# A change to a kernel

A Trainium2 kernel in raw Bass. Each change is traced through the code before it is run; then its result is given, and at the end why.

## The inputs

From the reference program:

~~~python
kernel_name = 'mk_recurrent_d1_jaxref_r8_0afde5'
~~~

The reference program's inputs, by name, type and shape:

~~~text
L0_attn_x: float32 [32, 256, 128]
L0_attn_ln1_w: float32 [128]
L0_attn_ln1_b: float32 [128]
L0_attn_ln2_w: float32 [128]
L0_attn_ln2_b: float32 [128]
L0_attn_time_decay: float32 [128]
L0_attn_time_first: float32 [128]
L0_attn_tmk: float32 [128]
L0_attn_tmv: float32 [128]
L0_attn_tmr: float32 [128]
L0_attn_att_kw: float32 [128, 128]
L0_attn_att_vw: float32 [128, 128]
L0_attn_att_rw: float32 [128, 128]
L0_attn_att_ow: float32 [128, 128]
L0_attn_f_tmk: float32 [128]
L0_attn_f_tmr: float32 [128]
L0_attn_f_kw: float32 [512, 128]
L0_attn_f_rw: float32 [128, 128]
L0_attn_f_vw: float32 [128, 512]
L0_ffn_gate_w: float32 [8, 128]
L0_ffn_shared_gate: float32 [256, 128]
L0_ffn_shared_up: float32 [256, 128]
L0_ffn_shared_down: float32 [128, 256]
L0_ffn_r_gate: float32 [8, 256, 128]
L0_ffn_r_up: float32 [8, 256, 128]
L0_ffn_r_down: float32 [8, 128, 256]
~~~

## The kernel

This version passes the check below. Parts that the changes do not touch are left out, as marked.

~~~python
import concourse.bass as bass
from concourse import mybir
from contextlib import ExitStack
BATCH, SEQ, CH = 32, 256, 128
TOKENS = BATCH * SEQ
P = 128
CHUNK = 512
BPC = CHUNK // SEQ
TPC = CHUNK // P
CHUNKS = TOKENS // CHUNK
TILES = TOKENS // P
FFN = 512
FQ = FFN // P
EXPERTS = 8
EF = 256
EQ = EF // P
GROUP = 4
GT = GROUP * TPC
XTILES = TILES + EXPERTS - 1
XROW = CH + 4
EXW = 2 * EF + EQ * CH
NOWHERE = 1 << 20
EPS = 1e-5
NEG = -1e38
NXS, NEW, NXH, NHX, AHEAD = 12, 5, 8, 3, 4
(V_G1, V_B1, V_G2, V_B2, V_DECAY, V_FIRST, V_TMK, V_TMV, V_TMR, V_FTMK, V_FTMR, V_W) = range(12)
# ... lines 27 to 59 stand in the diff
    f32, i32 = mybir.dt.float32, mybir.dt.int32
    ALU, ACT, AX = mybir.AluOpType, mybir.ActivationFunctionType, mybir.AxisListType
    xs_dram = nc.dram_tensor("tokens_by_expert", [XTILES * P, XROW], f32, kind="Internal").ap()
    routed_dram = nc.dram_tensor("routed_out", [TOKENS, CH], f32, kind="Internal").ap()
    ctx = ExitStack()
    with ctx:
        def sb(name, width, dt=f32):
            return ctx.enter_context(nc.sbuf_tensor(name, [P, width], dt))
        def sem(name):
            return ctx.enter_context(nc.semaphore(name))
        def bank(name):
            return ctx.enter_context(nc.psum_tensor(name, [P, CHUNK], f32))
        XN = sb("xn", TILES * XROW)
        XT = sb("xt", TOKENS)
        VEC = sb("vectors", 12)
        CST = sb("consts", NCST)
        ATT = sb("att", 5 * CH)
        FKW = sb("fkw", FFN)
        FVW = sb("fvw", FQ * CH)
        GW = sb("gw", EXPERTS)
        SUP = sb("sup", 2 * EF)
        SDN = sb("sdn", EQ * CH)
        PAD = sb("pad_row", XROW)
        R2 = sb("r2", TILES)
        POS = sb("pos", TILES, i32)
        ET = sb("expert_of_tile", 80, i32)
        NH = sb("minus_half", TILES)
# ... lines 87 to 94 stand in the diff
        XK, XV, XR = sb("xk", CHUNK), sb("xv", CHUNK), sb("xr", CHUNK)
# ... lines 96 to 102 left out
        X2, Z2 = sb("x2", CHUNK), sb("z2", CHUNK)
        BS2, MV2, SM2 = sb("x2_bs", TPC * 6), sb("x2_mv", TPC * 2), sb("x2_sm", 3 * TPC)
        H2 = sb("h2", BPC * (SEQ + 1))
        D2, XK2, XR2 = sb("d2", CHUNK), sb("xk2", CHUNK), sb("xr2", CHUNK)
# ... lines 107 to 127 stand in the diff
        s_pad = sem("pad_row_made")
        s_init = sem("constants_made")
        s_tok = sem("token_numbers_written")
        s_half = sem("output_weights_halved")
# ... lines 132 to 144 stand in the diff
        s_tt, s_tr = sem("tanh_d"), sem("tanh_r")
# ... lines 146 to 154 left out
        s_kv, s_u, s_s = sem("kv"), sem("u"), sem("s")
        s_sg, s_tg, s_su, s_hs = sem("sh_gate"), sem("sh_silu"), sem("sh_up"), sem("sh_h")
        s_sd, s_sh = sem("sh_down"), sem("sh_out")
        s_xs = [sem(f"xs_loaded{u}") for u in range(NXS)]
        s_ew = [sem(f"expert_weights_loaded{u}") for u in range(NEW)]
        s_xsc, s_bx, s_xh = sem("xs_scaled"), sem("x_transposed_and_down"), sem("xh_copied")
        s_gu, s_px, s_hx, s_dn = sem("gate_up"), sem("x_gated"), sem("x_h"), sem("x_down")
        s_yo = [sem(f"y_scattered{u}") for u in range(NXH)]
# ... lines 163 to 168 stand in the diff
            return VEC[:, n:n + 1]
        def tiles(ap):
            return ap.rearrange("p (j c) -> p j c", j=TPC)
# ... lines 172 to 179 left out
        def part(t, c, w):
            return t[:, c * w:(c + 1) * w]
        rows_of_xn = XN[:, :].rearrange("p (n c) -> p n c", c=XROW)
        def xn(c):
# ... lines 184 to 189 stand in the diff
        def rows(dram, c):
            return dram[c * CHUNK:(c + 1) * CHUNK, :].rearrange("(j p) c -> p j c", p=P)
        RT_CHOSEN = 4 * (CHUNKS // GROUP)
        RT_COUNTED = RT_CHOSEN + EXPERTS + 1
        RT_PLACED = RT_COUNTED + 12
# ... lines 195 to 202 stand in the diff
            else:
                eng.wait_ge(s_dn, t - 3)
        block = ctx.enter_context(nc.Block())
        def settle(eng):
            eng.sem_inc(s_settled, 1)
        @block.sync
        def _(sp):
            def load_x(c):
# ... lines 211 to 224 stand in the diff
                    sp.wait_ge(s_yo[m % NXH], 16 * (sent(m) + 1))
                sp.dma_start(XS[n % NXS][:, :], xs_dram[n * P:(n + 1) * P, :]).then_inc(s_xs[n % NXS], 16)
            def load_weights(n):
                if n >= NEW:
                    sp.wait_ge(s_dn, n - NEW + 1)
# ... lines 230 to 235 stand in the diff
                sp.wait_ge(s_sct[c], 16 * TPC)
            for n in range(NEW + AHEAD):
                load_rows(n)
            for n in range(NEW, XTILES):
# ... lines 240 to 298 stand in the diff
                if c > 0:
                    pe.wait_ge(s_d, c)
                for j in range(TPC):
                    last = nc.tensor.transpose(part(BK, j, P), part(Z1, j, P), ident)
                last.then_inc(s_z1t, 1)
            def key_value(c):
                pe.wait_ge(s_mix, 3 * c + 1)
                nc.tensor.matmul(BK[:, :], part(ATT, 0, CH), XK[:, :], start=True, stop=True).then_inc(s_k, 1)
# ... lines 307 to 314 stand in the diff
                if c > 1:
# ... lines 316 to 330 stand in the diff
            def z2_transpose(c):
# ... lines 332 to 350 left out
            def ffn_value(c):
                if c > 0:
                    pe.wait_ge(s_u, c)
                for q in range(FQ):
                    pe.wait_ge((s_kk, s_kd)[q % 2], 2 * c + 1 + q // 2)
                    for j in range(TPC):
                        last = nc.tensor.matmul(part(BO, j, CH), KK[:, q * CHUNK + j * P:q * CHUNK + (j + 1) * P],
                                                part(FVW, q, CH), start=(q + j == 0), stop=(q + j == FQ + TPC - 2))
# ... lines 359 to 395 stand in the diff
                    if n >= 2:
                        pe.wait_ge(s_hx, n - 1)
# ... lines 398 to 409 left out
                if n >= 2:
                    pe.wait_ge(s_hx, n - 1)
                    w, h = EW[(n - 2) % NEW], HX[(n - 2) % NHX]
                    for q in range(EQ):
# ... lines 414 to 427 stand in the diff
                    attention_out(i - 1)
                if P1:
                    z1_transpose(i + 1)
# ... lines 431 to 438 stand in the diff
                    z2_transpose(i - 1)
# ... lines 440 to 453 left out
                    receptance(i + 1)
# ... lines 455 to 472 stand in the diff
            for dst, src, s in ((VEC[:, 0:NVEC], vecs, s_w), (CST[:, :], cst, s_w), (GW[:, :], gate_w, s_w),
                                (ATT[:, :], att_w, s_wa), (SUP[:, :], sh_up, s_wa), (SDN[:, :], sh_dn, s_wa),
                                (FKW[:, :], f_kw, s_wa), (FVW[:, :], f_vw, s_wa)):
                act.dma_start(dst, src).then_inc(s, 16)
            def first_xn(c):
                act.wait_ge(s_nb, c + 1)
# ... lines 479 to 498 stand in the diff
                    act.wait_ge(s_mix, 3 * c)
                nc.scalar.activation(now(H1), batches(BK[:, :]), ACT.Identity, bias=vec(V_B1), scale=vec(V_G1))\
                  .then_inc(s_h1, 1)
# ... lines 502 to 542 left out
            def ffn_relu(c, q):
# ... lines 544 to 546 left out
                nc.scalar.activation(part(RK, q % 2, CHUNK), (FA, FB)[q % 2][:, :], ACT.Relu).then_inc(s_rk, 1)
            def ffn_square(c, q):
# ... lines 549 to 566 stand in the diff
                xs = XS[n % NXS]
                nc.scalar.activation(xs[:, 0:CH], xs[:, 0:CH], ACT.Identity, scale=xs[:, CH + 1:CH + 2])\
                  .then_inc(s_xsc, 1)
            def expert_slot(n):
# ... lines 571 to 581 left out
                if 0 <= n < XTILES:
                    act.wait_ge(s_gu, n + 1)
                    nc.scalar.activation(PX[n % 2][:, :], GU[n % 2][:, 0:EF], ACT.Silu).then_inc(s_px, 1)
                if 3 <= n + 4 < XTILES:
                    scale_rows(n + 4)
# ... lines 587 to 596 stand in the diff
                    elif kind == "E":
# ... lines 598 to 600 left out
            def step(i):
# ... lines 602 to 630 left out
                if C:
                    ffn_relu(i - 1, 2)
                    ffn_relu(i - 1, 3)
# ... lines 634 to 660 stand in the diff
        def _(pool):
            nc.gpsimd.memset(PAD[:, :], 0.0).then_inc(s_pad, 1)
            pool.wait_ge(s_pad, 1)
            nc.gpsimd.memset(PAD[:, CH:CH + 1].bitcast(i32), NOWHERE).then_inc(s_pad, 1)
# ... lines 665 to 670 left out
            pool.wait_ge(s_init, 4)
            def token_numbers():
                pool.wait_ge(s_w, 16 * 3)
                nc.gpsimd.tensor_copy(rows_of_xn[:, :, CH].bitcast(i32), CST[:, K_TOK:K_TOK + TILES]).then_inc(s_tok, 1)
# ... lines 675 to 696 stand in the diff
                    pool.wait_ge(s_mix, 3 * c)
# ... lines 698 to 723 left out
            def expert_slot(n):
                if n >= 2:
                    pool.wait_ge(s_xh, n + 3)
                    settle(pool)
                    nc.gpsimd.indirect_dma_start(
# ... lines 729 to 738 stand in the diff
                    scatter_rows(t)
            def step(i):
                C, T, P1 = 0 < i <= CHUNKS, i < CHUNKS, i + 1 < CHUNKS
                if C:
                    rstd_of_x2(i - 1)
                if P1:
# ... lines 745 to 769 stand in the diff
        def _(dve):
            def first_stats(c):
                dve.wait_ge(s_xi[c % 4], 16 * (c // 4 + 1))
                if c > 1:
# ... lines 774 to 784 stand in the diff
                ins.then_inc(s_rt, 1)
                dve.wait_ge(s_rt, done[0])
            E, J = EXPERTS, TILES
# ... lines 788 to 790 left out
            tot, before_me, counts, tiles_of, upto, base = rt[0], rt[1], rt[2], rt[3], rt[4], rt[5]
# ... lines 792 to 801 stand in the diff
                                             ALU.mult))
                link(nc.vector.tensor_reduce(POSF[:, a:b], cand, AX.X, ALU.max))
                nc.vector.tensor_tensor(oh_je, cand, POSF[:, a:b].unsqueeze(2).to_broadcast([P, GT, E]), ALU.is_equal)\
                  .then_inc(s_oh, 1)
            def routing_counts():
                dve.wait_ge(s_oh, CHUNKS // GROUP)
                for e in range(E):
                    link(nc.vector.tensor_tensor_scan(cum[:, e, :], CST[:, K_ONE:K_ONE + J], oh[:, e, :], 0.0,
                                                      ALU.mult, ALU.add))
# ... lines 811 to 818 stand in the diff
                link(nc.vector.tensor_tensor_scan(upto, CST[:, K_ONE:K_ONE + E], tiles_of, 0.0, ALU.mult, ALU.add))
                link(nc.vector.tensor_tensor(base, upto, tiles_of, ALU.subtract))
                link(nc.vector.tensor_scalar(base, base, float(P), -1.0, ALU.mult, ALU.add))
                link(nc.vector.tensor_tensor(base, base, before_me, ALU.add))
            def routing_rows():
                link(nc.vector.tensor_tensor(cum, cum, base.unsqueeze(2).to_broadcast([P, E, J]), ALU.add))
                link(nc.vector.tensor_tensor(cum, cum, oh, ALU.mult))
                link(nc.vector.tensor_reduce(POSF[:, :], CUM[:, :].rearrange("p (e j) -> p j e", e=E), AX.X, ALU.add))
                link(nc.vector.tensor_copy(POS[:, :], POSF[:, :]))
                X = 72
                last = CAND[0:1, 0:X * (E - 1)].rearrange("p (n e) -> p n e", e=E - 1)
                link(nc.vector.tensor_tensor(last, CST[0:1, K_TILE:K_TILE + X].unsqueeze(2).to_broadcast([1, X, E - 1]),
                                             upto[0:1, 0:E - 1].unsqueeze(1).to_broadcast([1, X, E - 1]), ALU.is_ge))
# ... lines 832 to 839 stand in the diff
                nc.vector.tensor_tensor(tiles(Z1[:, :]), xn(c), per_tile(part(R2, c, TPC)), ALU.mult)\
                  .then_inc(s_z1, 1)
# ... lines 842 to 916 left out
            def ffn_square(c, q):
# ... lines 918 to 921 left out
                nc.vector.tensor_tensor(part(KK, q, CHUNK), rk, rk, ALU.mult).then_inc(s_kd, 1)
            def make_s(c):
                dve.wait_ge(s_kv, c + 1)
# ... lines 925 to 939 stand in the diff
                    dve.wait_ge(s_px, n + 1)
                    if n >= NHX:
                        dve.wait_ge(s_dn, n - NHX + 1)
                    nc.vector.tensor_tensor(HX[n % NHX][:, :], PX[n % 2][:, :], GU[n % 2][:, EF:2 * EF], ALU.mult)\
                      .then_inc(s_hx, 1)
            def final_part(c):
# ... lines 946 to 965 stand in the diff
                    elif kind == "Z":
                        final_part(n)
            def step(i):
                C, T, P1 = 0 < i <= CHUNKS, i < CHUNKS, i + 1 < CHUNKS
# ... lines 970 to 992 stand in the diff
# ... lines 993 to 1005 left out
                if P1:
# ... lines 1007 to 1033 stand in the diff
    import numpy as np
# ... lines 1035 to 1075 left out
~~~

## The check

Each version is built for the chip and then run in the instruction-level simulator with its race detector on. The run must end, and the outputs must be finite and agree with the reference within bounds. A version can fail by a data race, a semaphore race, a deadlock, NaN or inf, wrong values, a read of memory that it has not written, or a refusal by the build. The simulator fills memory that was never written with NaN and refuses most reads of bytes that still belong to an earlier tile. The race detector takes semaphore waits and drains, with what follows from them, as order. Queue order serves between TensorE's matmuls and transposes, except in the row-tile case below; on another engine it does not order a compute instruction's write after an earlier compute instruction's read, whatever the distance. It also counts as data races, when nothing orders them, two engines on one PSUM bank and 32-partition quadrant, reads included; two matmuls from different row tiles of one tiling mode into one bank and quadrant; and two Pool instructions in which different Q7 cores both read or both write the same 16 partitions, the cores being counted from each operand's start partition. A wait on an engine's compute instruction covers its earlier compute instructions. Most reads of SBUF or PSUM bytes last written under another tensor's name are refused, padding included.

## Change 1, to the kernel above

~~~diff
--- before.py
+++ after.py
@@ -27,33 +27,40 @@
 NVEC = 11
 K_ID, K_TRI, K_ONE, K_E8, K_CAP, K_TILE, K_TOK = 0, 128, 256, 384, 392, 456, 536
 NCST = K_TOK + TILES
-EARLY, LATE = 14, 16
-E_STEP = 6
+FIRST = 4
+E_STEP, E_PLACE = 7, 4
+HELD = 3
+ADDED = 12
 def plan():
     steps = [[[] for _ in range(8)] for _ in range(CHUNKS + 2)]
-    shared = [("S", m, q) for m in range(EARLY) for q in range(2)] + [("D", EARLY - 1, 0)]
-    for k in range(8):
-        steps[0][k].append(shared.pop(0))
-    for i in range(1, E_STEP):
-        for k in (0, 2, 4, 6):
-            steps[i][k].append(shared.pop(0))
-    steps[E_STEP][0] += shared
+    def put(place, *item):
+        steps[place // 8][place % 8].append(item)
+    for c in range(FIRST, CHUNKS):
+        place = 2 * (c - FIRST)
+        for kind, lag in (("A", 0), ("B", 2), ("C", 3), ("G", 5)):
+            put(place + lag, kind, c)
+    for part, place in enumerate((4, 12, 20, 28, 29, 30, 31)):
+        put(place, "R", part)
+    shared = [("S", m, q) for m in range(CHUNKS) for q in range(2)] + [("D", CHUNKS - 1)]
+    del shared[:2]
+    for i in range(E_STEP):
+        for k in ((1, 4, 7) if i < 3 else (0, 2, 3, 5, 6)):
+            put(8 * i + k, *shared.pop(0))
+    for k, item in enumerate(shared):
+        put(8 * E_STEP + k, *item)
     slots = [("E", n) for n in range(-2, XTILES + 2)]
-    steps[E_STEP][0] += slots[:2]
+    first, places = 8 * E_STEP + E_PLACE, 8 * (CHUNKS - 1 - E_STEP) - E_PLACE
+    for slot in slots[:2]:
+        put(first, *slot)
     slots = slots[2:]
-    width = 9
     for n, slot in enumerate(slots):
-        place = n * 8 * width // len(slots)
-        steps[E_STEP + place // 8][place % 8].append(slot)
-    late = [("S", m, q) for m in range(EARLY, LATE) for q in range(2)] + [("D", LATE - 1, 0)]
-    for k, item in zip((0, 1, 2, 3, 4), late):
-        steps[CHUNKS][k].append(item)
-    for c in range(6):
-        steps[CHUNKS - 1][c + 2].append(("Z", c))
-    for c in range(6, CHUNKS - 3):
-        steps[CHUNKS][c - 6].append(("Z", c))
-    for c in range(CHUNKS - 3, CHUNKS + 1):
-        steps[CHUNKS + 1][0].append(("Z", c))
+        put(first + n * places // len(slots), *slot)
+    for c in range(7):
+        put(8 * (CHUNKS - 1) + 1 + c, "Z", c)
+    for c in range(7, 15):
+        put(8 * CHUNKS + c - 7, "Z", c)
+    put(8 * CHUNKS + 8, "Z", 15)
+    put(8 * CHUNKS + 9, "Z", 16)
     return steps
 PLAN = plan()
 def program(nc, x, vecs, cst, att_w, f_kw, f_vw, gate_w, sh_up, sh_dn, ex_w, out):
@@ -87,8 +94,9 @@
         XI = [sb(f"xi{u}", CHUNK) for u in range(4)]
         BS = [sb(f"bs{u}", TPC * 6) for u in range(2)]
         MV = sb("mv", TILES * 2)
-        NM, VE, RS, NB, V2 = (sb(n, TILES) for n in ("nm", "ve", "rs", "nb", "v2"))
-        MX, POSF = sb("mx", TILES), sb("posf", TILES)
+        VE, RS = sb("ve", 2 * TILES), sb("rs", 2 * TILES)
+        NM, NB, SD = (sb(n, TILES) for n in ("nm", "nb", "sd"))
+        MX, POSF, SC = sb("mx", TILES), sb("posf", TILES), sb("sc", TILES)
         RT = sb("rt", 8 * EXPERTS)
         Z1, D1 = sb("z1", CHUNK), sb("d1", CHUNK)
         H1 = sb("h1", BPC * (SEQ + 1))
@@ -107,21 +115,23 @@
         TF, UU = sb("tf", CHUNK), D2
         RK = sb("rk", 2 * CHUNK)
         KK = sb("kk", FQ * CHUNK)
-        CAND, OH, CUM = (KK[:, k * TILES * EXPERTS:(k + 1) * TILES * EXPERTS] for k in range(3))
         TG = [sb(f"tg{q}", CHUNK) for q in range(EQ)]
         HS = [sb(f"hs{u}", EQ * CHUNK) for u in range(2)]
         XS = [sb(f"xs{u}", XROW) for u in range(NXS)]
         EW = [sb(f"ew{u}", EXW) for u in range(NEW)]
-        XH = [sb(f"xh{u}", P + CH) for u in range(NXH)]
+        XHS = sb("xh", NXH * (P + CH))
+        XH = [XHS[:, u * (P + CH):(u + 1) * (P + CH)] for u in range(NXH)]
+        LG, CAND, OH, CUM = (XHS[:, k * TILES * EXPERTS:(k + 1) * TILES * EXPERTS] for k in range(4))
         PX = [sb(f"px{u}", EF) for u in range(2)]
         HX = [sb(f"hx{u}", EF) for u in range(NHX)]
+        SH = [EW[c][:, 0:CHUNK] for c in range(HELD)]
         RR = [EW[u][:, 0:CHUNK] for u in range(4)]
         BK, BV = bank("bank_k"), bank("bank_v")
         FA, FB = bank("bank_fa"), bank("bank_fb")
-        FBA = (FB, FA)
         BO = bank("bank_out")
         RING = [bank(f"bank_ring{u}") for u in range(3)]
         GU, BX = RING[0:2], RING[2]
+        SG, SU, BF = RING
         s_w = sem("vectors_constants_router_loaded")
         s_wa = sem("attention_and_shared_weights_loaded")
         s_fill = sem("xs_dram_filled")
@@ -132,13 +142,14 @@
         s_settled = sem("settled")
         s_xi = [sem(f"x_loaded{u}") for u in range(4)]
         s_bn, s_mv, s_nm, s_ve = sem("x_partial_stats"), sem("x_stats"), sem("x_minus_mean"), sem("x_var_eps")
-        s_rs, s_nb = sem("x_rstd"), sem("x_minus_mean_rstd")
+        s_rs, s_nb, s_ve2, s_sd = sem("x_rstd"), sem("x_minus_mean_rstd"), sem("xn_var_eps"), sem("x_std")
         s_xn, s_xnt, s_xt = sem("xn_made"), sem("xn_transposed"), sem("xt_made")
-        s_v2, s_r2 = sem("xn_variance"), sem("r2")
+        s_r2, s_lgc = sem("r2"), sem("logits_kept")
         s_w0, s_w1 = sem("decay_exp"), sem("decay_negated")
         s_lg, s_rt, s_oh, s_rm = sem("logits"), sem("routing_chain"), sem("routing_side_chain"), sem("routing_prefix")
         s_sc = sem("scores_made")
         s_sct = [sem(f"rows_of_chunk{c}_scattered") for c in range(CHUNKS)]
+        s_held = sem("held_results_moved")
         s_z1, s_z1t, s_h1, s_d1, s_mix = sem("z1"), sem("z1_transposed"), sem("h1"), sem("d1"), sem("mixed")
         s_k, s_v, s_r = sem("k"), sem("v"), sem("r")
         s_pp, s_a, s_b, s_d, s_e1, s_e2 = sem("running_max"), sem("a"), sem("b"), sem("d"), sem("e1"), sem("e2")
@@ -163,6 +174,7 @@
         s_fx = [sem(f"final_x_loaded{u}") for u in range(4)]
         s_fr_in = [sem(f"final_routed_loaded{u}") for u in range(4)]
         s_fy, s_fw, s_fv, s_fo = sem("final_y"), sem("final_silu"), sem("final_gated"), sem("final_out")
+        s_pre = sem("x_copied_to_out")
         s_out = [sem(f"out_stored{u}") for u in range(4)]
         ident = CST[:, K_ID:K_ID + P]
         def vec(n):
@@ -184,6 +196,8 @@
             return rows_of_xn[:, c * TPC:(c + 1) * TPC, 0:CH]
         def xn_tile(t):
             return XN[:, t * XROW:t * XROW + CH]
+        def halves(t, c):
+            return t[:, 2 * c * TPC:(2 * c + 1) * TPC], t[:, (2 * c + 1) * TPC:2 * (c + 1) * TPC]
         def stats(t, a, b):
             v = t[:, 2 * a:2 * b].rearrange("p (j s) -> p s j", s=2)
             return v[:, 0, :], v[:, 1, :]
@@ -195,8 +209,6 @@
         RT_DONE = RT_PLACED + 2
         def sent(n):
             return sum(1 for m in range(2, n) if m % NXH == n % NXH)
-        def ring(k):
-            return RING[k % 3]
         def transposed(eng, t):
             if t < 4:
                 eng.wait_ge(s_bx, t + 1)
@@ -211,14 +223,12 @@
                 if c >= 4:
                     sp.wait_ge(s_xn, c - 3)
                 sp.dma_start(tiles(XI[c % 4][:, :]), rows(x, c)).then_inc(s_xi[c % 4], 16)
-            for c in range(4):
+            for c in range(CHUNKS):
                 load_x(c)
-            for c in range(4, CHUNKS):
-                load_x(c)
-                if c == CHUNKS - 1:
-                    sp.wait_ge(s_pad, 2)
-                    sp.dma_start(xs_dram.rearrange("(n p) c -> p n c", p=P),
-                                 PAD[:, :].unsqueeze(1).to_broadcast([P, XTILES, XROW])).then_inc(s_fill, 16)
+            sp.wait_ge(s_pad, 2)
+            sp.dma_start(xs_dram.rearrange("(n p) c -> p n c", p=P),
+                         PAD[:, :].unsqueeze(1).to_broadcast([P, XTILES, XROW])).then_inc(s_fill, 16)
+            sp.dma_start(out[0:ADDED * CHUNK, :], x[0:ADDED * CHUNK, :]).then_inc(s_pre, 16)
             def load_rows(n):
                 if n >= NXS:
                     m = n - NXS + 2
@@ -230,6 +240,7 @@
                 e = nc.sync.value_load(ET[0:1, n:n + 1], min_val=0, max_val=EXPERTS - 1)
                 sp.dma_start(EW[n % NEW][:, :], ex_w[bass.ds(e * P, P), :]).then_inc(s_ew[n % NEW], 16)
             sp.wait_ge(s_rt, RT_DONE)
+            sp.wait_ge(s_held, HELD)
             for n in range(NEW):
                 load_weights(n)
             for c in range(CHUNKS):
@@ -240,59 +251,44 @@
                 load_weights(n)
                 if n + AHEAD < XTILES:
                     load_rows(n + AHEAD)
-            def load_final_x(c):
-                if c >= 4:
-                    sp.wait_ge(s_fo, c - 3)
-                else:
-                    sp.wait_ge(s_xn, CHUNKS)
-                sp.dma_start(tiles(XI[c % 4][:, :]), rows(x, c)).then_inc(s_fx[c % 4], 16)
             def load_final_routed(c):
                 if c >= 4:
                     sp.wait_ge(s_fy, c - 3)
                 sp.dma_start(tiles(RR[c % 4]), rows(routed_dram, c)).then_inc(s_fr_in[c % 4], 16)
             def store(c):
-                sp.wait_ge(s_fo, c + 1)
+                sp.wait_ge(s_fo, c - ADDED + 1)
                 sp.dma_start(rows(out, c), xn(c)).then_inc(s_out[c % 4], 16)
-            for c in range(4):
-                load_final_x(c)
+            sp.wait_ge(s_xn, CHUNKS)
+            for c in range(ADDED, CHUNKS):
+                sp.dma_start(tiles(XI[c % 4][:, :]), rows(x, c)).then_inc(s_fx[c % 4], 16)
             for u in range(NXH):
                 sp.wait_ge(s_yo[u], 16 * sum(1 for m in range(2, XTILES + 2) if m % NXH == u))
-            for c in range(4):
+            for c in range(CHUNKS):
                 load_final_routed(c)
-            for c in range(CHUNKS):
-                if c + 4 < CHUNKS:
-                    load_final_routed(c + 4)
-                if c > 0:
-                    store(c - 1)
-                    if c + 3 < CHUNKS:
-                        load_final_x(c + 3)
-            store(CHUNKS - 1)
+            for c in range(ADDED, CHUNKS):
+                store(c)
             for u in range(4):
                 sp.wait_ge(s_out[u], 16 * (CHUNKS // 4))
         @block.tensor
         def _(pe):
             def first_transpose(c):
                 pe.wait_ge(s_xn, c + 1)
-                if c >= 2:
-                    pe.wait_ge(s_xt, c - 1)
-                b = (BO, BV)[c % 2]
-                for j in range(TPC):
-                    last = nc.tensor.transpose(part(b, j, P), xn_tile(c * TPC + j), ident)
+                if c > 0:
+                    pe.wait_ge(s_lgc, c)
+                for j in range(TPC):
+                    last = nc.tensor.transpose(part(BF, j, P), xn_tile(c * TPC + j), ident)
                 last.then_inc(s_xnt, 1)
             def logits(c):
                 pe.wait_ge(s_xt, c + 1)
-                g = c // GROUP
-                if c % GROUP == 0 and g > 1:
-                    pe.wait_ge(s_rt, 4 * (g - 2) + 2)
-                for j in range(TPC):
-                    t = c * TPC + j
-                    last = nc.tensor.matmul(part(FBA[g % 2], t % GT, EXPERTS), part(XT, t, P), GW[:, :],
+                for j in range(TPC):
+                    last = nc.tensor.matmul(part(BF, j, EXPERTS), part(XT, c * TPC + j, P), GW[:, :],
                                             start=True, stop=True)
                 last.then_inc(s_lg, 1)
             def routing_prefix():
                 pe.wait_ge(s_rt, RT_COUNTED)
-                nc.tensor.matmul(FB[:, 0:EXPERTS], CST[:, K_TRI:K_TRI + P], RT[:, 0:EXPERTS], start=True, stop=True)
-                nc.tensor.matmul(FB[:, EXPERTS:2 * EXPERTS], CST[:, K_ONE:K_ONE + P], RT[:, 0:EXPERTS],
+                pe.wait_ge(s_lgc, CHUNKS)
+                nc.tensor.matmul(BF[:, 0:EXPERTS], CST[:, K_TRI:K_TRI + P], RT[:, 0:EXPERTS], start=True, stop=True)
+                nc.tensor.matmul(BF[:, EXPERTS:2 * EXPERTS], CST[:, K_ONE:K_ONE + P], RT[:, 0:EXPERTS],
                                  start=True, stop=True).then_inc(s_rm, 1)
             def z1_transpose(c):
                 pe.wait_ge(s_z1, c + 1)
@@ -307,8 +303,6 @@
                 pe.wait_ge(s_mix, 3 * c + 2)
                 if c > 0:
                     pe.wait_ge(s_n2, c)
-                else:
-                    pe.wait_ge(s_xt, CHUNKS)
                 nc.tensor.matmul(BV[:, :], part(ATT, 1, CH), XV[:, :], start=True, stop=True).then_inc(s_v, 1)
             def receptance(c):
                 pe.wait_ge(s_mix, 3 * c + 3)
@@ -316,15 +310,11 @@
                     pe.wait_ge(s_rk, 4 * c - 5)
                 elif c > 0:
                     pe.wait_ge(s_tr, c)
-                else:
-                    pe.wait_ge(s_rt, RT_CHOSEN - 2)
                 nc.tensor.matmul(FA[:, :], part(ATT, 2, CH), XR[:, :], start=True, stop=True).then_inc(s_r, 1)
             def attention_out(c):
                 pe.wait_ge(s_rw, c + 1)
                 if c > 0:
                     pe.wait_ge(s_rk, 4 * c)
-                else:
-                    pe.wait_ge(s_rt, RT_DONE)
                 for j in range(TPC):
                     last = nc.tensor.matmul(part(FB, j, CH), part(RW, j, P), part(ATT, 3, CH), start=True, stop=True)
                 last.then_inc(s_att, 1)
@@ -359,37 +349,33 @@
                 last.then_inc(s_kv, 1)
             def shared_down(m):
                 pe.wait_ge(s_hs, 2 * m + 2)
-                b, h = ring(5 * (m + 1) + 2), HS[m % 2]
+                pe.wait_ge(s_tg, min(2 * m + 3, 2 * CHUNKS))
+                h = HS[m % 2]
                 for j in range(TPC):
                     for q in range(EQ):
-                        last = nc.tensor.matmul(part(b, j, CH), h[:, q * CHUNK + j * P:q * CHUNK + (j + 1) * P],
+                        last = nc.tensor.matmul(part(SG, j, CH), h[:, q * CHUNK + j * P:q * CHUNK + (j + 1) * P],
                                                 part(SDN, q, CH), start=(q == 0), stop=(q == EQ - 1))
                 last.then_inc(s_sd, 1)
             def shared_part(m, q):
                 if q == 0:
-                    if m == EARLY:
-                        pe.wait_ge(s_hx, XTILES)
-                        pe.wait_ge(s_xh, XTILES + 4)
-                    if m > 1:
-                        pe.wait_ge(s_sh, m - 1)
-                    elif m == 0:
-                        pe.wait_ge(s_xt, 1)
-                else:
-                    pe.wait_ge(s_tg, 2 * m + 1)
-                nc.tensor.matmul(ring(5 * m + 3 * q)[:, :], part(SUP, q, P), part(XT, m, CHUNK), start=True, stop=True)\
+                    pe.wait_ge(s_xt, m + 1)
+                if m + q > 0:
+                    pe.wait_ge(s_tg, 2 * m + q)
+                if m > 0 and q == 1:
+                    pe.wait_ge(s_sh, m)
+                nc.tensor.matmul(SG[:, :], part(SUP, q, P), part(XT, m, CHUNK), start=True, stop=True)\
                   .then_inc(s_sg, 1)
-                if q == 1:
-                    pe.wait_ge(s_hs, 2 * m + 1)
-                elif m > 0:
-                    pe.wait_ge(s_tg, 2 * m)
-                nc.tensor.matmul(ring(5 * m + 3 * q + 1)[:, :], part(SUP, EQ + q, P), part(XT, m, CHUNK),
+                if m + q > 0:
+                    pe.wait_ge(s_hs, 2 * m + q)
+                nc.tensor.matmul(SU[:, :], part(SUP, EQ + q, P), part(XT, m, CHUNK),
                                  start=True, stop=True).then_inc(s_su, 1)
-                if q == 0 and m not in (0, EARLY):
+                if q == 0 and m > 0:
                     shared_down(m - 1)
             def expert_slot(n):
                 if n == -2:
-                    pe.wait_ge(s_hs, 2 * EARLY)
-                    pe.wait_ge(s_sh, EARLY)
+                    pe.wait_ge(s_hs, 2 * CHUNKS)
+                    pe.wait_ge(s_sh, CHUNKS)
+                    pe.wait_ge(s_rt, RT_PLACED)
                 if 0 <= n < XTILES:
                     pe.wait_ge(s_xh, n + 1)
                     pe.wait_ge(s_ew[n % NEW], 16 * (n // NEW + 1))
@@ -414,14 +400,33 @@
                         last = nc.tensor.matmul(BX[:, P:P + CH], part(h, q, P), part(w, 2 * EQ + q, CH),
                                                 start=(q == 0), stop=(q == EQ - 1))
                     last.then_inc(s_dn, 1)
+            def final_sum(c):
+                if c < CHUNKS:
+                    b = RING[c % 3]
+                    pe.wait_ge(s_fr_in[c % 4], 16 * (c // 4 + 1))
+                    if c >= 3:
+                        pe.wait_ge(s_fw, c - 2)
+                    elif c == 0:
+                        pe.wait_ge(s_hx, XTILES)
+                        pe.wait_ge(s_xh, XTILES + 4)
+                    nc.tensor.matmul(b[:, :], ident, RR[c % 4], start=True, stop=False)
+                    nc.tensor.matmul(b[:, :], ident, part(XT, c, CHUNK), start=False, stop=True).then_inc(s_fy, 1)
             def fill(i, k):
                 for kind, n, q in [(item + (0,))[:3] for item in PLAN[i][k]]:
-                    if kind == "S":
+                    if kind == "B":
+                        first_transpose(n)
+                    elif kind == "C":
+                        logits(n)
+                    elif kind == "R" and n == 5:
+                        routing_prefix()
+                    elif kind == "S":
                         shared_part(n, q)
                     elif kind == "D":
                         shared_down(n)
                     elif kind == "E":
                         expert_slot(n)
+                    elif kind == "Z":
+                        final_sum(n)
             def step(i):
                 C, P1 = 0 < i <= CHUNKS, i + 1 < CHUNKS
                 if C:
@@ -431,8 +436,6 @@
                 fill(i, 0)
                 fill(i, 1)
                 fill(i, 2)
-                if i == 0:
-                    routing_prefix()
                 fill(i, 3)
                 fill(i, 4)
                 if C:
@@ -455,18 +458,22 @@
                 if C:
                     ffn_value(i - 1)
             pe.wait_ge(s_w, 16 * 3)
-            for c in range(CHUNKS):
-                first_transpose(c)
-                if c > 0:
-                    logits(c - 1)
-                if c == 9:
-                    z1_transpose(0)
-            logits(CHUNKS - 1)
+            first_transpose(0)
+            z1_transpose(0)
+            logits(0)
             pe.wait_ge(s_wa, 16 * 5)
             pe.wait_ge(s_half, 1)
+            shared_part(0, 0)
+            first_transpose(1)
+            logits(1)
+            shared_part(0, 1)
+            first_transpose(2)
             key_value(0)
+            logits(2)
             receptance(0)
-            for i in range(CHUNKS + 1):
+            first_transpose(3)
+            logits(3)
+            for i in range(CHUNKS + 2):
                 step(i)
         @block.scalar
         def _(act):
@@ -479,20 +486,23 @@
                 for j in range(TPC):
                     t = c * TPC + j
                     last = nc.scalar.activation(xn_tile(t), part(XI[c % 4], j, P), ACT.Identity,
-                                                bias=NB[:, t:t + 1], scale=RS[:, t:t + 1])
+                                                bias=NB[:, t:t + 1], scale=part(RS, 2 * c * TPC + j, 1))
                 last.then_inc(s_xn, 1)
             def first_xt(c):
                 act.wait_ge(s_xnt, c + 1)
-                nc.scalar.activation(part(XT, c, CHUNK), (BO, BV)[c % 2][:, :], ACT.Copy).then_inc(s_xt, 1)
-            def second_rstd(a, b, n):
-                act.wait_ge(s_v2, 3 * n + 3)
-                nc.scalar.activation(R2[:, a:b], V2[:, a:b], ACT.Ln).then_inc(s_r2, 1)
-                act.wait_ge(s_r2, 2 * n + 1)
-                nc.scalar.activation(R2[:, a:b], R2[:, a:b], ACT.Exp, scale=-0.5).then_inc(s_r2, 1)
+                nc.scalar.activation(part(XT, c, CHUNK), BF[:, :], ACT.Copy).then_inc(s_xt, 1)
             def scores():
                 act.wait_ge(s_rt, RT_CHOSEN - 3)
                 act.wait_ge(s_tok, 1)
-                nc.scalar.activation(rows_of_xn[:, :, CH + 1], MX[:, :], ACT.Sigmoid).then_inc(s_sc, 1)
+                nc.scalar.activation(SC[:, :], MX[:, :], ACT.Exp, scale=-1.0).then_inc(s_sc, 1)
+                act.wait_ge(s_sc, 1)
+                nc.scalar.activation(SC[:, :], SC[:, :], ACT.Ln, bias=CST[:, K_ONE:K_ONE + 1]).then_inc(s_sc, 1)
+                act.wait_ge(s_sc, 2)
+                nc.scalar.activation(rows_of_xn[:, :, CH + 1], SC[:, :], ACT.Exp, scale=-1.0).then_inc(s_sc, 1)
+            def move_held(c):
+                act.wait_ge(s_s, c + 1)
+                act.wait_ge(s_sct[c], 16 * TPC)
+                nc.scalar.activation(xn(c), tiles(SH[c]), ACT.Copy).then_inc(s_held, 1)
             def make_h1(c):
                 act.wait_ge(s_z1t, c + 1)
                 if c > 0:
@@ -549,18 +559,16 @@
                 act.wait_ge(s_rk, 4 * c + q + 1)
                 if q == 0 and c > 0:
                     act.wait_ge(s_kv, c)
-                elif q == 0:
-                    act.wait_ge(s_rt, RT_DONE)
                 nc.scalar.activation(part(KK, q, CHUNK), part(RK, q % 2, CHUNK), ACT.Square).then_inc(s_kk, 1)
             def shared_out(m):
                 act.wait_ge(s_sd, m + 1)
-                nc.scalar.activation(part(XT, m, CHUNK), ring(5 * (m + 1) + 2)[:, :], ACT.Copy).then_inc(s_sh, 1)
+                nc.scalar.activation(part(XT, m, CHUNK), SG[:, :], ACT.Copy).then_inc(s_sh, 1)
             def shared_part(m, q):
                 act.wait_ge(s_sg, 2 * m + q + 1)
                 if m > 0:
                     act.wait_ge(s_hs, 2 * m + q - 1)
-                nc.scalar.activation(TG[q][:, :], ring(5 * m + 3 * q)[:, :], ACT.Silu).then_inc(s_tg, 1)
-                if q == 0 and m not in (0, EARLY):
+                nc.scalar.activation(TG[q][:, :], SG[:, :], ACT.Silu).then_inc(s_tg, 1)
+                if q == 0 and m > 0:
                     shared_out(m - 1)
             def scale_rows(n):
                 act.wait_ge(s_xs[n % NXS], 16 * (n // NXS + 1))
@@ -587,10 +595,14 @@
             def final_part(c):
                 if c < CHUNKS:
                     act.wait_ge(s_fy, c + 1)
-                    nc.scalar.activation(part(XT, c, CHUNK), part(XT, c, CHUNK), ACT.Silu).then_inc(s_fw, 1)
+                    nc.scalar.activation(part(XT, c, CHUNK), RING[c % 3][:, :], ACT.Silu).then_inc(s_fw, 1)
             def fill(i, k):
                 for kind, n, q in [(item + (0,))[:3] for item in PLAN[i][k]]:
-                    if kind == "S":
+                    if kind == "B":
+                        first_xn(n)
+                    elif kind == "C":
+                        first_xt(n)
+                    elif kind == "S":
                         shared_part(n, q)
                     elif kind == "D":
                         shared_out(n)
@@ -634,27 +646,34 @@
                     ffn_square(i - 1, 2)
                 if P1:
                     decays(i + 1)
+                if i == 3:
+                    scores()
                 if T:
                     nc.scalar.preload_act_table_set("silu_and_others")
+                if i == 5:
+                    for c in range(HELD):
+                        move_held(c)
             nc.scalar.preload_act_table_set("natural_log_exp_and_others")
             act.wait_ge(s_w, 16 * 3)
             nc.scalar.activation(vec(V_W), vec(V_DECAY), ACT.Exp).then_inc(s_w0, 1)
-            for c in range(CHUNKS):
-                first_xn(c)
-                if c > 0:
-                    first_xt(c - 1)
-                if c == 5:
-                    second_rstd(0, GT, 0)
-                    act.wait_ge(s_wa, 16 * 5)
-                    nc.scalar.activation(part(ATT, 3, CH), part(ATT, 3, CH), ACT.Copy, scale=0.5).then_inc(s_half, 1)
-                if c == 10:
-                    act.wait_ge(s_init, 3)
-                    make_h1(0)
-            first_xt(CHUNKS - 1)
-            second_rstd(GT, TILES, 1)
+            nc.scalar.preload_act_table_set("silu_and_others")
+            first_xn(0)
+            first_xt(0)
+            act.wait_ge(s_init, 3)
+            make_h1(0)
+            first_xn(1)
+            act.wait_ge(s_wa, 16 * 5)
+            nc.scalar.activation(part(ATT, 3, CH), part(ATT, 3, CH), ACT.Copy, scale=0.5).then_inc(s_half, 1)
+            first_xt(1)
+            shared_part(0, 0)
+            first_xn(2)
+            first_xt(2)
+            shared_part(0, 1)
+            first_xn(3)
+            nc.scalar.preload_act_table_set("natural_log_exp_and_others")
             decays(0)
-            scores()
             nc.scalar.preload_act_table_set("silu_and_others")
+            first_xt(3)
             for i in range(CHUNKS + 2):
                 step(i)
         @block.gpsimd
@@ -675,22 +694,23 @@
             def first(c):
                 a, b = c * TPC, (c + 1) * TPC
                 mean, var = stats(MV, a, b)
+                ve, ve2 = halves(VE, c)
+                rs, rs2 = halves(RS, c)
                 pool.wait_ge(s_mv, TPC * (c + 1))
                 settle(pool)
-                nc.gpsimd.tensor_scalar(VE[:, a:b], var, EPS, None, ALU.add).then_inc(s_ve, 1)
+                nc.gpsimd.tensor_scalar(ve, var, EPS, None, ALU.add).then_inc(s_ve, 1)
+                nc.gpsimd.tensor_scalar(ve2, var, 1.0 + EPS, EPS * EPS, ALU.mult, ALU.add).then_inc(s_ve2, 1)
                 nc.gpsimd.tensor_scalar(NM[:, a:b], mean, -1.0, None, ALU.mult).then_inc(s_nm, 1)
                 pool.wait_ge(s_ve, c + 1)
-                nc.gpsimd.tensor_tensor(RS[:, a:b], VE[:, a:b], NH[:, 0:TPC], ALU.pow).then_inc(s_rs, 1)
+                pool.wait_ge(s_ve2, c + 1)
+                nc.gpsimd.tensor_tensor(part(RS, c, 2 * TPC), part(VE, c, 2 * TPC), NH[:, 0:2 * TPC], ALU.pow)\
+                  .then_inc(s_rs, 1)
                 pool.wait_ge(s_nm, c + 1)
                 pool.wait_ge(s_rs, c + 1)
-                nc.gpsimd.tensor_tensor(NB[:, a:b], NM[:, a:b], RS[:, a:b], ALU.mult).then_inc(s_nb, 1)
-            def second_variance(a, b, n):
-                mean, var = stats(MV, a, b)
-                nc.gpsimd.tensor_tensor(V2[:, a:b], RS[:, a:b], var, ALU.mult).then_inc(s_v2, 1)
-                pool.wait_ge(s_v2, 3 * n + 1)
-                nc.gpsimd.tensor_tensor(V2[:, a:b], V2[:, a:b], RS[:, a:b], ALU.mult).then_inc(s_v2, 1)
-                pool.wait_ge(s_v2, 3 * n + 2)
-                nc.gpsimd.tensor_scalar(V2[:, a:b], V2[:, a:b], EPS, None, ALU.add).then_inc(s_v2, 1)
+                nc.gpsimd.tensor_tensor(NB[:, a:b], NM[:, a:b], rs, ALU.mult).then_inc(s_nb, 1)
+                nc.gpsimd.tensor_tensor(SD[:, a:b], ve, rs, ALU.mult).then_inc(s_sd, 1)
+                pool.wait_ge(s_sd, c + 1)
+                nc.gpsimd.tensor_tensor(R2[:, a:b], SD[:, a:b], rs2, ALU.mult).then_inc(s_r2, 1)
             def make_d1(c):
                 pool.wait_ge(s_h1, c + 1)
                 if c > 0:
@@ -729,10 +749,21 @@
                         routed_dram, bass.IndirectOffsetOnAxis(ap=XS[(n - 2) % NXS][:, CH:CH + 1].bitcast(i32), axis=0),
                         XH[n % NXH][:, P:P + CH], None,
                         bounds_check=TOKENS - 1, oob_is_err=False).then_inc(s_yo[n % NXH], 16)
+            def final_store(c):
+                if 0 < c <= ADDED:
+                    if c == 1:
+                        pool.wait_ge(s_pre, 16)
+                    pool.wait_ge(s_fv, c)
+                    settle(pool)
+                    nc.gpsimd.dma_start(rows(out, c - 1), xn(c - 1), accum_op=ALU.add).then_inc(s_out[(c - 1) % 4], 16)
             def fill(i, k):
                 for kind, n, q in [(item + (0,))[:3] for item in PLAN[i][k]]:
-                    if kind == "E":
+                    if kind == "A":
+                        first(n)
+                    elif kind == "E":
                         expert_slot(n)
+                    elif kind == "Z":
+                        final_store(n)
             sending = iter(range(TILES))
             def scatter(count):
                 for _, t in zip(range(count), sending):
@@ -745,25 +776,23 @@
                     make_d1(i + 1)
                 for k in range(4):
                     fill(i, k)
-                if 0 < i < E_STEP:
-                    scatter(12)
+                if i == 4:
+                    pool.wait_ge(s_fill, 16)
+                    pool.wait_ge(s_rt, RT_PLACED)
+                    pool.wait_ge(s_sc, 3)
+                    pool.wait_ge(s_tok, 1)
+                if 4 <= i <= E_STEP:
+                    scatter(18)
                 for k in range(4, 8):
                     fill(i, k)
-                if i == 0:
-                    pool.wait_ge(s_fill, 16)
-                    pool.wait_ge(s_rt, RT_PLACED)
-                    pool.wait_ge(s_sc, 1)
-                    pool.wait_ge(s_tok, 1)
-                    scatter(4)
                 if T:
                     make_rw(i)
+            first(0)
             token_numbers()
-            for c in range(CHUNKS):
-                first(c)
-                if c == 3:
-                    second_variance(0, GT, 0)
-            second_variance(GT, TILES, 1)
+            first(1)
+            first(2)
             make_d1(0)
+            first(3)
             for i in range(CHUNKS + 2):
                 step(i)
         @block.vector
@@ -774,11 +803,13 @@
                     dve.wait_ge(s_mv, TPC * (c - 1))
                 for j in range(TPC):
                     nc.vector.bn_stats(part(BS[c % 2], j, 6), part(XI[c % 4], j, P)).then_inc(s_bn, 1)
-            def first_aggregate(c):
                 dve.wait_ge(s_bn, TPC * c + TPC)
                 settle(dve)
                 for j in range(TPC):
                     nc.vector.bn_aggr(part(MV, c * TPC + j, 2), part(BS[c % 2], j, 6)).then_inc(s_mv, 1)
+            def keep_logits(c):
+                dve.wait_ge(s_lg, c + 1)
+                nc.vector.tensor_copy(part(LG, c, TPC * EXPERTS), BF[:, 0:TPC * EXPERTS]).then_inc(s_lgc, 1)
             done = [0]
             def link(ins):
                 done[0] += 1
@@ -792,10 +823,10 @@
             cmp = CAND[:, :].rearrange("p (e k) -> p e k", e=E)
             def routing_choice(g):
                 a, b = g * GT, (g + 1) * GT
-                lg = part(FBA[g % 2], 0, GT * E).rearrange("p (j e) -> p j e", e=E)
+                lg = part(LG, g, GT * E).rearrange("p (j e) -> p j e", e=E)
                 cand = part(CAND, g, GT * E).rearrange("p (j e) -> p j e", e=E)
                 oh_je = OH[:, :].rearrange("p (e j) -> p j e", e=E)[:, a:b, :]
-                dve.wait_ge(s_lg, GROUP * (g + 1))
+                dve.wait_ge(s_lgc, GROUP * (g + 1))
                 link(nc.vector.tensor_reduce(MX[:, a:b], lg, AX.X, ALU.max))
                 link(nc.vector.tensor_tensor(cand, lg, MX[:, a:b].unsqueeze(2).to_broadcast([P, GT, E]), ALU.is_equal))
                 link(nc.vector.tensor_tensor(cand, cand, CST[:, K_E8:K_E8 + E].unsqueeze(1).to_broadcast([P, GT, E]),
@@ -811,8 +842,8 @@
                 link(nc.vector.tensor_copy(tot, cum[:, :, J - 1]))
             def routing_starts():
                 dve.wait_ge(s_rm, 1)
-                link(nc.vector.tensor_copy(before_me, FB[:, 0:E]))
-                link(nc.vector.tensor_copy(counts, FB[:, E:2 * E]))
+                link(nc.vector.tensor_copy(before_me, BF[:, 0:E]))
+                link(nc.vector.tensor_copy(counts, BF[:, E:2 * E]))
                 link(nc.vector.tensor_tensor(cmp, counts.unsqueeze(2).to_broadcast([P, E, J]),
                                              CST[:, K_CAP:K_CAP + J].unsqueeze(1).to_broadcast([P, E, J]), ALU.is_gt))
                 link(nc.vector.tensor_reduce(tiles_of, cmp, AX.X, ALU.add))
@@ -832,8 +863,17 @@
                 nc.vector.tensor_reduce(CUM[0:1, 0:X], last, AX.X, ALU.add).then_inc(s_oh, 1)
                 dve.wait_ge(s_oh, CHUNKS // GROUP + 1)
                 link(nc.vector.tensor_copy(ET[0:1, 0:X], CUM[0:1, 0:X]))
+            def routing(n):
+                if n < CHUNKS // GROUP:
+                    routing_choice(n)
+                elif n == 4:
+                    routing_counts()
+                elif n == 5:
+                    routing_starts()
+                else:
+                    routing_rows()
             def make_z1(c):
-                dve.wait_ge(s_r2, 2 if c < GROUP else 4)
+                dve.wait_ge(s_r2, c + 1)
                 dve.wait_ge(s_xn, c + 1)
                 if c > 0:
                     dve.wait_ge(s_z1t, c)
@@ -925,15 +965,17 @@
                 dve.wait_ge(s_tf, c + 1)
                 nc.vector.scalar_tensor_tensor(UU[:, :], TF[:, :], 1.0, BO[:, :], ALU.add, ALU.mult).then_inc(s_u, 1)
                 dve.wait_ge(s_u, c + 1)
-                dve.wait_ge(s_sct[c], 16 * TPC)
-                nc.vector.scalar_tensor_tensor(xn(c), tiles(UU[:, :]), 0.5, tiles(X2[:, :]), ALU.mult, ALU.add)\
+                if c >= HELD:
+                    dve.wait_ge(s_sct[c], 16 * TPC)
+                dst = xn(c) if c >= HELD else tiles(SH[c])
+                nc.vector.scalar_tensor_tensor(dst, tiles(UU[:, :]), 0.5, tiles(X2[:, :]), ALU.mult, ALU.add)\
                   .then_inc(s_s, 1)
             def shared_part(m, q):
                 dve.wait_ge(s_tg, 2 * m + q + 1)
                 dve.wait_ge(s_su, 2 * m + q + 1)
                 if q == 0 and m > 1:
                     dve.wait_ge(s_sd, m - 1)
-                nc.vector.tensor_tensor(part(HS[m % 2], q, CHUNK), TG[q][:, :], ring(5 * m + 3 * q + 1)[:, :], ALU.mult)\
+                nc.vector.tensor_tensor(part(HS[m % 2], q, CHUNK), TG[q][:, :], SU[:, :], ALU.mult)\
                   .then_inc(s_hs, 1)
             def expert_slot(n):
                 if 0 <= n < XTILES:
@@ -946,20 +988,24 @@
                 if c > 0:
                     dve.wait_ge(s_fw, c)
                     dve.wait_ge(s_s, c)
+                    if c == 1:
+                        dve.wait_ge(s_held, HELD)
                     nc.vector.tensor_tensor(xn(c - 1), tiles(part(XT, c - 1, CHUNK)), xn(c - 1), ALU.mult)\
                       .then_inc(s_fv, 1)
-                if c < CHUNKS:
-                    dve.wait_ge(s_fr_in[c % 4], 16 * (c // 4 + 1))
-                    dve.wait_ge(s_sh, c + 1)
-                    nc.vector.tensor_tensor(part(XT, c, CHUNK), RR[c % 4], part(XT, c, CHUNK), ALU.add).then_inc(s_fy, 1)
-                if c > 0:
+                if c > ADDED:
                     u = (c - 1) % 4
                     dve.wait_ge(s_fv, c)
-                    dve.wait_ge(s_fx[u], 16 * ((c - 1) // 4 + 1))
+                    dve.wait_ge(s_fx[u], 16)
                     nc.vector.tensor_tensor(xn(c - 1), xn(c - 1), tiles(XI[u][:, :]), ALU.add).then_inc(s_fo, 1)
             def fill(i, k):
                 for kind, n, q in [(item + (0,))[:3] for item in PLAN[i][k]]:
-                    if kind == "S":
+                    if kind == "A":
+                        first_stats(n)
+                    elif kind == "G":
+                        keep_logits(n)
+                    elif kind == "R":
+                        routing(n)
+                    elif kind == "S":
                         shared_part(n, q)
                     elif kind == "E":
                         expert_slot(n)
@@ -970,23 +1016,17 @@
                 if C:
                     make_x2(i - 1)
                 fill(i, 0)
-                if i == 0:
-                    routing_counts()
                 if T:
                     wkv_b(i)
                 fill(i, 1)
                 if T:
                     wkv_a(i)
                 fill(i, 2)
-                if i == 0:
-                    routing_starts()
                 if T:
                     den_and_num(i)
                 fill(i, 3)
                 if P1:
                     time_mixes(i + 1)
-                if i == 0:
-                    routing_rows()
                 fill(i, 4)
                 if C:
                     channel_mixes(i - 1)
@@ -1007,27 +1047,26 @@
                     differences(i + 1)
                 if C:
                     make_s(i - 1)
-            for c in range(CHUNKS):
-                first_stats(c)
-                if c > 0:
-                    first_aggregate(c - 1)
-                if c == 1:
-                    dve.wait_ge(s_w, 16 * 3)
-                    dve.wait_ge(s_w0, 1)
-                    nc.vector.tensor_scalar(vec(V_W), vec(V_W), -1.0, None, ALU.mult).then_inc(s_w1, 1)
-                    dve.wait_ge(s_w1, 1)
-                    dve.wait_ge(s_init, 3)
-                if c in (7, 11):
-                    routing_choice((c - 7) // GROUP)
-                if c == 9:
-                    make_z1(0)
-            first_aggregate(CHUNKS - 1)
+            first_stats(0)
+            dve.wait_ge(s_w, 16 * 3)
+            dve.wait_ge(s_w0, 1)
+            nc.vector.tensor_scalar(vec(V_W), vec(V_W), -1.0, None, ALU.mult).then_inc(s_w1, 1)
+            dve.wait_ge(s_w1, 1)
+            dve.wait_ge(s_init, 3)
+            first_stats(1)
+            make_z1(0)
+            first_stats(2)
+            keep_logits(0)
+            first_stats(3)
             time_mixes(0)
-            routing_choice(2)
-            routing_choice(3)
+            shared_part(0, 0)
+            keep_logits(1)
+            make_z1(1)
             running_max(0)
             differences(0)
-            make_z1(1)
+            shared_part(0, 1)
+            keep_logits(2)
+            keep_logits(3)
             for i in range(CHUNKS + 2):
                 step(i)
 def constants():
~~~

### Trace

**Step 1, the diff in order.**
- `plan()` is rewritten: items A, B, C, G and R for the first norm and routing, S/D for the shared expert, E slots from place 60, Z from place 121.
- Statistics: VE and RS double in width; SD, SC and LG are new. LG/CAND/OH/CUM alias the new XHS instead of KK. SH aliases EW[0..2].
- PSUM: RING becomes SG, SU, BF (BF is also BX).
- Semaphores: `s_ve2`, `s_sd`, `s_lgc`, `s_held` and `s_pre` are added; `s_v2` is removed.
- SP: loads all x, fills xs_dram, copies x to `out`, waits `s_held`, and has a new final part.
- PE: first transposes and logits share BF, shared parts use SG/SU, `final_sum` is new, and the loop runs to CHUNKS+2.
- ACT: new prologue, `scores` from Exp/Ln/Exp, `move_held`.
- Pool: `first` also makes R2; accumulating stores; scatter runs in steps 4 to 7.
- DVE: `keep_logits`, `routing(n)`, held results, shorter `final_part`.

**Step 2, space and aliases.** XHS is 8·256 = 2048 floats, and four slices of 64·8 = 512 fill it exactly. Could an expert's XH write land on CUM while routing still reads it? XH copies follow row loads, and SP issues those after `sp.wait_ge(s_rt, RT_DONE)`. The links count 16, 25, 37, 39, and 39 is the ET copy, the last CUM read. That closes it. EW is 768 wide, so SH's 512 fits.

**Step 3, statistics.** `halves(VE, c)` gives columns 8c..8c+3 and 8c+4..8c+7, and `part(VE, c, 2 * TPC)` covers 8c..8c+7. For c=0, 1 and 15 the slices are 0..7, 8..15 and 120..127 of 128. ACT's `part(RS, 2 * c * TPC + j, 1)` picks column 8c+j, matching. R2 = sqrt(v+e)·(v(1+e)+e²)^-0.5 = 1/sqrt(v/(v+e)+e), which is the old quantity. Each Pool read waits on `s_ve`, `s_ve2`, `s_rs` or `s_sd`. Sound.

**Step 4, scores.** exp(-m), ln(1+·), exp(-·) is the sigmoid. The bias is a column of K_ONE. `s_sc` reaches 3, and Pool waits for 3. `act.wait_ge(s_rt, RT_CHOSEN - 3)` is 13, the maximum of group 3, which DVE does at place 28, in step 3. ACT reaches it at the end of step 3.

**Step 5, routing order on DVE.** G(c) is at 2(c-4)+5: G(7)=11 before R1=12, G(11)=19 before R2=20, G(15)=27 before R3=28. The routing is fed in time by DVE's own order.

**Step 6, BF's handover between PE and DVE.** PE's `first_transpose(c)` has `pe.wait_ge(s_lgc, c)`, so it needs `keep_logits(c-1)`. The places are B(c)=2(c-4)+2 and G(c-1)=2(c-5)+5=2(c-4)+3. So PE waits at place p for what DVE issues at place p+1. Question: between its places p and p+1, does DVE need anything that PE issues after p?

Prologue: PE's `first_transpose(1)` waits `s_lgc` 1, from `keep_logits(0)`. DVE reaches that after `make_z1(0)` and `first_stats(2)`. Neither needs PE's later work. For c=4, B is place 2 and waits for `s_lgc` 4, which the prologue gives.

Step 0: B(5) at place 4 waits for 5, from G(4) at place 5. Between fills 4 and 5 DVE has `if C: channel_mixes(i - 1)`, and C is false at i=0. That line does not hold DVE.

B(6) is at place 6 with G(5) at 7; the lines between DVE's fills 6 and 7 are left out. B(7) is place 8 (step 1, k0) with G(6) at 9 (k1); DVE has `wkv_b(1)` between, whose k and v come from earlier PE work. B(8) is place 10 (k2), G(7) at 11 (k3); between is `den_and_num(1)`, whose PE inputs also come from step 0.

Step 1, k4: B(9) is place 2·5+2 = 12. PE waits `s_lgc` ≥ 9, the increment of `keep_logits(8)`. G(8) is place 2·4+5 = 13, step 1, k5.

PE's order here is `fill(i, 4)`, `if C:`, `z2_transpose(i - 1)`. So with i=1 PE holds at `fill(1, 4)` before it issues `z2_transpose(0)`.

DVE's order is `fill(i, 4)`, `if C:`, `channel_mixes(i - 1)`, with `fill(i, 5)` later. So `channel_mixes(0)` comes before `keep_logits(8)`.

**Step 7, does channel_mixes(0) need z2_transpose(0)?** Its body is left out. The buffers named are H2 with `BPC * (SEQ + 1)` columns (the time axis along the free dimension), D2, XK2 and XR2. H1 has that same shape and is filled by `make_h1`, which waits `s_z1t`, the transpose of Z1. The channel mixes of chunk 0 therefore mix the transposed, normalised X2 of chunk 0, and Z2 reaches that layout only through `z2_transpose(0)`. The only call in the printed code is the one in PE's step 1, after `fill(1, 4)`.

The cycle is: PE at `first_transpose(9)` waits for DVE's `keep_logits(8)`; DVE's queue is strict FIFO and stands at `channel_mixes(0)`, which waits for H2/D2 of chunk 0; those wait for PE's `z2_transpose(0)`, behind `first_transpose(9)`. The TensorE page of the Trainium skill lets only LDWEIGHTS be pulled ahead, and MATMULs start in program order, so PE cannot pass its wait. Nothing else increments `s_lgc`.

Could `s_lgc` already be 9? By DVE's `fill(1, 4)` it has kept chunks 0..7, eight increments. It is 8. The cycle holds for every timing.

**Step 8, other places, briefly.** Scatter: 18 tiles in step 4 cover chunks 0..3, so `make_s(3)` in step 4 has its `s_sct[3]`. Held results: `move_held` waits `s_s` and `s_sct[c]`, and the weight loads wait `s_held`; ACT reaches it in step 5, so that chain is closed. The shared list has 31 items after the two of the prologue: 9 + 20 by step 6 and two at places 56 and 57, before E at 60. The last E is place 119, before Z at 121.

Final: `final_sum(c)` for c≥3 waits `s_fw` c-2, which frees bank (c-3)%3. RR is reloaded after `s_fy` c-3. XT is overwritten by ACT after `s_fy`. The accumulate into `out` waits `s_pre` 16 and writes chunks 0..11; stores write 12..15, so they are disjoint.

**Step 9, weighing.** No data race or wrong value came out of the printed lines. The blockage in step 1 comes before scatter, experts and finals. It rests on one left-out body, `channel_mixes`, whose need for the transposed Z2 follows from its buffers and order. Forecast: PE, DVE and then all engines stop in step 1, with `s_lgc` at 8 where 9 is awaited.

Verdict before the run: it deadlocks (chance of passing: 11 in 100).

### Result

The version failed with a data race.

~~~text
PsumBankConflict: PSUM bank conflict (core 0): PE WRITE(bank_ring0) and the earlier Activation READ(bank_ring0) both use PSUM bank 5, partitions 0-31, and nothing orders them: the earlier instruction is Activation instruction #39 and engine PE is only synchronized with Activation instructions through #38.
Prior Instruction I-3998 : ACT Activation wait:S[sh_down]>=1 out=[dt.float32@xt_set:[[8192, 128], [1, 512]]] in=[dt.float32@bank_ring0_set:[[512, 128], [1, 512]], 0, 1, 0] func=ActivationFunctionType.Copy  update:S[sh_out]++1
Current Instruction I-1565 :  PE Matmult wait:S[sh_silu]>=3 out=[dt.float32@bank_ring0_set:[[512, 128], [1, 128]]] in=[dt.float32@sdn_set:[[256, 128], [1, 128]], dt.float32@hs0_set:[[1024, 128], [1, 128]]] start_tensor_calc=True stop_tensor_calc=False tile_size=(128, 128) tile_position=(0, 0) 
~~~

## Trying a fix

The message pairs `shared_out(0)`, Activation #39, waiting `sh_down` ≥ 1, with `shared_down(0)`, which PE starts after `sh_silu` ≥ 3, Activation #38. That read should follow the write, so `sh_down` was raised too early. The change binds `s_sd` to `sem("x_std")`; the later printed `s_sd, s_sh = sem("sh_down"), sem("sh_out")` rebinds it. Pool's `first(0)` therefore raises `sh_down`. `x_std` needs a name of its own; renaming it touches only added lines.

Steps 6 and 7 hold as a second fault behind it: B(9) at place 12 awaits G(8) at 13, across `channel_mixes(0)`, which likely needs `z2_transpose(0)`. Each G must precede the next B. C beside B, G one place later, gives that: G(8) at 11, B(9) at 12.

~~~diff
--- before.py
+++ after.py
@@ -38,5 +38,5 @@
     for c in range(FIRST, CHUNKS):
         place = 2 * (c - FIRST)
-        for kind, lag in (("A", 0), ("B", 2), ("C", 3), ("G", 5)):
+        for kind, lag in (("A", 0), ("B", 2), ("C", 2), ("G", 3)):
             put(place + lag, kind, c)
     for part, place in enumerate((4, 12, 20, 28, 29, 30, 31)):
@@ -143,5 +143,5 @@
         s_xi = [sem(f"x_loaded{u}") for u in range(4)]
         s_bn, s_mv, s_nm, s_ve = sem("x_partial_stats"), sem("x_stats"), sem("x_minus_mean"), sem("x_var_eps")
-        s_rs, s_nb, s_ve2, s_sd = sem("x_rstd"), sem("x_minus_mean_rstd"), sem("xn_var_eps"), sem("x_std")
+        s_rs, s_nb, s_ve2, s_xstd = sem("x_rstd"), sem("x_minus_mean_rstd"), sem("xn_var_eps"), sem("x_std")
         s_xn, s_xnt, s_xt = sem("xn_made"), sem("xn_transposed"), sem("xt_made")
         s_r2, s_lgc = sem("r2"), sem("logits_kept")
@@ -709,6 +709,6 @@
                 pool.wait_ge(s_rs, c + 1)
                 nc.gpsimd.tensor_tensor(NB[:, a:b], NM[:, a:b], rs, ALU.mult).then_inc(s_nb, 1)
-                nc.gpsimd.tensor_tensor(SD[:, a:b], ve, rs, ALU.mult).then_inc(s_sd, 1)
-                pool.wait_ge(s_sd, c + 1)
+                nc.gpsimd.tensor_tensor(SD[:, a:b], ve, rs, ALU.mult).then_inc(s_xstd, 1)
+                pool.wait_ge(s_xstd, c + 1)
                 nc.gpsimd.tensor_tensor(R2[:, a:b], SD[:, a:b], rs2, ALU.mult).then_inc(s_r2, 1)
             def make_d1(c):
~~~

With its own name, `x_std` leaves `sh_down` to `shared_down` alone, so `shared_out` reads after the write. G(c) now falls one place before B(c+1); G(7), G(11) and G(15) fall at 9, 17 and 25, still before R1 to R3. PE and ACT now exchange BF within one place, as B already did for `s_xn`. The left-out step lines could still hide a cycle near place k=6, and later parts have never run; passing seems somewhat likelier than not. Chance of passing: 64 in 100.

The patched version failed with a semaphore race.

~~~text
SemaphoreRace: SP (I-1475) increments semaphore 248:out_stored0 from 48 to 64 and is not ordered after Pool (I-8561)'s wait for it >= 48, which can be met by Pool (I-6693) (incremented it to 16), Pool (I-6705) (incremented it to 32), Pool (I-6731) (incremented it to 48) and also by Pool (I-6705) (incremented it to 32), Pool (I-6731) (incremented it to 48) and this update: on hardware the wait may pass after either.
~~~

### A second try, on top of the first

The first fault is gone, and no blockage shows up to these stores; the first try left another slip hidden behind it. SP's I-1475 raises `out_stored0` from 48 to 64; Pool's I-8561 waits there for 48, met by Pool's three increments or by two of them and SP's. The change lets Pool's `final_store` raise `s_out[(c - 1) % 4]` for chunks 0 to 11, three per semaphore, and SP's `store` raise `s_out[c % 4]` for 12 to 15. Printed Pool code ends without such a wait; it likely closes Pool's block over its own stores.

Each semaphore needs a single issuing engine. Pool's twelve on three semaphores and SP's four on `s_out[3]` make 64 each, so SP's last waits stand, and no semaphore is added.

~~~diff
--- before.py
+++ after.py
@@ -258,5 +258,5 @@
             def store(c):
                 sp.wait_ge(s_fo, c - ADDED + 1)
-                sp.dma_start(rows(out, c), xn(c)).then_inc(s_out[c % 4], 16)
+                sp.dma_start(rows(out, c), xn(c)).then_inc(s_out[3], 16)
             sp.wait_ge(s_xn, CHUNKS)
             for c in range(ADDED, CHUNKS):
@@ -756,5 +756,5 @@
                     pool.wait_ge(s_fv, c)
                     settle(pool)
-                    nc.gpsimd.dma_start(rows(out, c - 1), xn(c - 1), accum_op=ALU.add).then_inc(s_out[(c - 1) % 4], 16)
+                    nc.gpsimd.dma_start(rows(out, c - 1), xn(c - 1), accum_op=ALU.add).then_inc(s_out[(c - 1) % 3], 16)
             def fill(i, k):
                 for kind, n, q in [(item + (0,))[:3] for item in PLAN[i][k]]:
~~~

`s_out[0]` to `s_out[2]` now take four increments of 16 from Pool alone and `s_out[3]` four from SP alone, so no wait for a full count can be met by the other engine. SP's closing waits for 64 on each still cover all sixteen stores. Several stores share a semaphore in flight, but only full counts are printed as awaited. What remains is the comparison with the reference, not yet seen, and a possible later race. Chance of passing: 86 in 100.

The patched version passed the check.

The pass confirms rename, placement and store semaphores together; no run tested one alone, and the patched version was not run on a chip. It cures the two reported faults; logits lose their one-place lag behind B. "Each G must precede the next B" asks too much: G(8) at 12 would still stand before `channel_mixes(0)`. "Each semaphore needs a single issuing engine" does too: Pool and DVE both raise `s_settled`, which no engine waits for. That `channel_mixes(0)` needs `z2_transpose(0)` was inferred across left-out lines. Pool's wait for 48 is in the message, but no printed line makes it, and its place at the end of Pool's block is a guess.

## Why change 1 failed

The deciding rule is the code's: the engine functions run after both bindings, so the last one wins. The kernel before the change bound `s_sd` once, and PE's `shared_down` alone raised it. A chip would be harmed: the copy can put SG's earlier contents into XT, and by the PSUM page of the Trainium skill an overlap raises `PSUM_COLLISION` and corrupts reads.

The second run's rule: an increment that a wait for at least a count did not count makes no semaphore race with that wait when ordered after the wait or after the increments it counted. SP's was ordered after neither. Before the change, SP made all stores to `out`.

The trace in hindsight. Step 3 went wrong: "Each Pool read waits on `s_ve`, `s_ve2`, `s_rs` or `s_sd`. Sound." It took `s_sd` for a new semaphore, as step 1 had listed it. No step walked SG's handover between PE and ACT.

Step 8 found the stores to `out` disjoint, which is true of their addresses, but left out that Pool and SP raised the same `s_out` semaphores.

Step 9's "No data race or wrong value came out of the printed lines" therefore misled, and the verdict of a deadlock named a failure other than the reported one: the race stands at place 1 of step 0, before place 12.

The cycle of steps 6 and 7 is likely a real fault, though no run showed it. Its place arithmetic holds. The patched version lacks it: with `("G", 3)`, `keep_logits(8)` is at place 11, before `channel_mixes(0)`.

To carry over. When a change adds a semaphore, search the whole kernel for another binding of its Python name, and list every increment that reaches the object finally bound before trusting any wait on it.
